# A change to a kernel

A Trainium2 kernel in Tile. Each change is traced through the code before it is run; then its result is given, and at the end why.

## The inputs

From the reference program:

~~~python
kernel_name = 'mk_conv_seq_d1_conv_nhwc128_f3ea0d'
~~~

The reference program's inputs, by name, type and shape:

~~~text
x: float32 [2, 256, 128, 128]
L0_conv_ln_t_w: float32 [128]
L0_conv_ln_t_b: float32 [128]
L0_conv_t_wi: float32 [384, 128]
L0_conv_t_bi: float32 [384]
L0_conv_t_wo: float32 [128, 128]
L0_conv_t_bo: float32 [128]
L0_conv_ln_f_w: float32 [128]
L0_conv_ln_f_b: float32 [128]
L0_conv_f_wi: float32 [384, 128]
L0_conv_f_bi: float32 [384]
L0_conv_f_wo: float32 [128, 128]
L0_conv_f_bo: float32 [128]
L0_conv_ln_n_w: float32 [128]
L0_conv_ln_n_b: float32 [128]
L0_conv_w1: float32 [512, 128]
L0_conv_b1: float32 [512]
L0_conv_w2: float32 [128, 512]
L0_conv_b2: float32 [128]
~~~

## The kernel

This version passes the check below. Parts that the changes do not touch are left out, as marked.

~~~python
import math
from contextlib import ExitStack
from functools import partial
import concourse.bass as bass
import concourse.tile as tile
from concourse import mybir
from concourse.masks import make_identity
from concourse._compat import with_exitstack
F32 = mybir.dt.float32
BF16 = mybir.dt.bfloat16
I32 = mybir.dt.int32
AF = mybir.ActivationFunctionType
ALU = mybir.AluOpType
AX = mybir.AxisListType
PSUM = bass.MemoryType.PSUM
DRAM = bass.MemoryType.DRAM
P = 128
H = 4
D = 32
BAND = 16
EPS = 1e-5
NEG = -1e38
NT = 4
GA = 8
GB = 16
RUN = 32
SAFE = 30.0
LARGE = 1e20
EXP_SET = "natural_log_exp_and_others"
class Consts:
    pass
def load_constants(ctx, tc, x, t_wiT, t_woT, f_wiT, f_woT, w1T, w2T, cols, rows):
    nc = tc.nc
    B, T, FB, C = x.shape
    k = Consts()
    k.NI = w1T.shape[1] // P
    const = ctx.enter_context(tc.tile_pool(name="const", bufs=1))
    k.const = const
    k.cols = const.tile([P, 16], F32, name="cols_sb")
    nc.sync.dma_start(k.cols, cols)
    k.rows = const.tile([P, 3, C], F32, name="rows_sb")
    for i in range(3):
        nc.sync.dma_start(k.rows[:, i, :], rows[i : i + 1, :].partition_broadcast(P).squeeze(1))
    def weight(src, n, name):
        t = const.tile([P, n], F32, name=name)
        nc.scalar.dma_start(t, src)
        return t
# ... lines 48 to 50 left out
    k.w2T = const.tile([P, k.NI, C], F32, name="w2T_sb")
    nc.scalar.dma_start(k.w2T, w2T.rearrange("(j p) c -> p j c", p=P))
    k.ident = const.tile([P, P], F32, name="ident")
    make_identity(nc, k.ident)
    k.mhalf = const.tile([P, NT], F32, name="mhalf")
    nc.vector.memset(k.mhalf, -0.5)
    dram = ctx.enter_context(tc.tile_pool(name="dram", bufs=1, space=DRAM))
    k.x1 = [dram.tile([T, FB, C], F32, name=f"x1_{b}") for b in range(B)]
    return k
def shifted_path(tc, k, x, out):
    nc = tc.nc
    B, T, FB, C = x.shape
    NI = k.NI
    NC_T = T // P
    scale = 1.0 / math.sqrt(D)
    with ExitStack() as ctx:
        gconst = ctx.enter_context(tc.tile_pool(name="gconst", bufs=1))
        xpool = ctx.enter_context(tc.tile_pool(name="gx", bufs=3))
        work = ctx.enter_context(tc.tile_pool(name="gwork", bufs=3))
        small = ctx.enter_context(tc.tile_pool(name="gsmall", bufs=6))
        ps_s = ctx.enter_context(tc.tile_pool(name="gps_s", bufs=2, space=PSUM))
        ps = ctx.enter_context(tc.tile_pool(name="gps", bufs=4, space=PSUM))
        ident_b = gconst.tile([P, P], BF16, name="ident_b")
        nc.vector.tensor_copy(ident_b, k.ident)
        mask_t = gconst.tile([P, 3, P], BF16, name="mask_t")
# ... lines 76 to 81 left out
        mask_f = gconst.tile([P, NT, P], BF16, name="mask_f")
# ... lines 83 to 89 left out
        for i in (2, 7):
            t = gconst.tile([P, 1], F32, name=f"bqs{i}")
            nc.vector.tensor_scalar_mul(t, k.cols[:, i : i + 1], scale)
            bqs.append(t)
        def col(i):
            return k.cols[:, i : i + 1]
        def norm_transposed(src, w_col, b_col):
            stats = small.tile([P, NT, 6], F32, name="stats")
            mv = small.tile([P, NT, 2], F32, name="mv")
# ... lines 99 to 101 left out
            rstd = small.tile([P, NT], F32, name="rstd")
            nc.gpsimd.tensor_scalar(rstd, mv[:, :, 1], EPS, None, ALU.add)
            nc.gpsimd.tensor_tensor(rstd, rstd, k.mhalf, ALU.pow)
            xh = work.tile([P, NT, C], F32, name="xh")
            xp = ps.tile([P, NT * P], F32, name="xp", tag="ps")
# ... lines 107 to 111 left out
            xnT = work.tile([P, NT * P], F32, name="xnT")
            nc.scalar.activation(xnT, xp, AF.Identity, bias=col(b_col), scale=col(w_col))
            return xnT
        def attention(src, dst, which, banks, mask, exp_after):
# ... lines 116 to 118 left out
            qp = ps.tile([P, NT * P], F32, name="qp", tag="ps")
            nc.tensor.matmul(qp, wi[:, 0:C], xnT, start=True, stop=True)
            qT = work.tile([P, NT * P], F32, name="qT")
            nc.scalar.activation(qT, qp, AF.Identity, bias=bqs[which], scale=scale)
            kp = ps.tile([P, NT * P], F32, name="kp", tag="ps")
            nc.tensor.matmul(kp, wi[:, C : 2 * C], xnT, start=True, stop=True)
            kT = work.tile([P, NT * P], F32, name="kT")
            nc.scalar.activation(kT, kp, AF.Identity, bias=col(c0 + 3), scale=1.0)
            vp = ps.tile([P, NT, C], F32, name="vp", tag="ps")
# ... lines 128 to 131 left out
            v = work.tile([P, NT, C], F32, name="v")
            nc.vector.tensor_copy(v, vp)
            pT = {}
            for bi, (rows_, _) in enumerate(banks):
                nb = sum(len(ks) for _, _, ks in rows_)
                nr = len(rows_)
                for hp in range(H // 2):
                    sp = ps_s.tile([P, 2, 512], F32, name="sp")
# ... lines 140 to 153 left out
                    nmax = small.tile([P, 2, nr], F32, name="nmax")
# ... lines 155 to 165 left out
                    p = work.tile([P, 2, nb * P], F32, name="p", tag="p")
                    rsum = small.tile([P, 2, nr], F32, name="rsum")
# ... lines 168 to 192 left out
                    for j in range(2):
                        tp = ps.tile([P, 512], F32, name="tp", tag="ps")
# ... lines 195 to 198 left out
                        t = work.tile([P, nb * P], F32, name="pT", tag="pT", bufs=6)
# ... lines 200 to 204 left out
            op = ps.tile([P, NT * P], F32, name="op", tag="ps")
# ... lines 206 to 215 left out
            oT = work.tile([P, NT * P], F32, name="oT")
            nc.scalar.activation(oT, op, AF.Identity, bias=col(c0 + 4), scale=1.0)
            yp = ps.tile([P, NT, C], F32, name="yp", tag="ps")
# ... lines 219 to 223 left out
        def order_act(ins, after):
            if after is not None:
                tc.add_manual_dep(
                    ins.ins, after.name,
                    mybir.DependencyInfo(mybir.DependencyClass.NoSync, mybir.DependencyReason.DATA),
                    reason="activation tables",
                )
# ... lines 231 to 235 left out
        for b in range(B):
            xv = x[b].rearrange("(o p) f c -> p o f c", p=P)
            x1v = k.x1[b].rearrange("(o p) f c -> p o f c", p=P)
            for f0 in range(0, FB, GA):
                xt = xpool.tile([P, GA, NC_T, C], F32, name="xt", tag="x")
                for o in range(NC_T):
                    nc.sync.dma_start(xt[:, :, o, :], xv[:, o, f0 : f0 + GA, :])
                for g in range(0, GA, seq_per):
                    cur = xt[:, g : g + seq_per].rearrange("p f o c -> p (f o) c")
                    rd = work.tile([P, NT, C], F32, name="rd")
# ... lines 246 to 255 left out
        for b in range(B):
            x1v = k.x1[b].rearrange("t f c -> f t c")
            outv = out[b].rearrange("t f c -> f t c")
            for t0 in range(0, T, GB):
                xt = xpool.tile([P, GB, C], F32, name="xb", tag="x")
                nc.sync.dma_start(xt, x1v[:, t0 : t0 + GB, :])
                x2 = xpool.tile([P, GB, C], F32, name="x2", tag="x2", bufs=2)
# ... lines 263 to 271 left out
                for g in range(0, GB, NT):
                    cur = x2[:, g : g + NT, :]
                    xnT = norm_transposed(lambda i: cur[:, i, :], 10, 11)
                    hT = work.tile([P, NI, NT * P], F32, name="hT", bufs=2)
                    for j in range(NI):
                        hp_ = ps.tile([P, NT * P], F32, name="hp", tag="ps")
# ... lines 278 to 281 left out
                    res = work.tile([P, NT, C], F32, name="res")
# ... lines 283 to 285 left out
                    zp = ps.tile([P, NT, C], F32, name="zp", tag="ps")
                    for i in range(NT):
                        for j in range(NI):
# ... lines 289 to 291 left out
                            )
                    nc.vector.tensor_tensor(res, zp, res, ALU.add)
                    nc.sync.dma_start(outv[:, t0 + g : t0 + g + NT, :], res)
def fold(tc, k):
    nc = tc.nc
    const = k.const
    C = P
    scale = 1.0 / math.sqrt(D)
    def col(i):
        return k.cols[:, i : i + 1]
    k.ones = const.tile([P, P], F32, name="ones")
    nc.vector.memset(k.ones, 1.0)
    k.wf, k.wn, k.bq, k.orow = [], [], [], []
    tests = const.tile([P, 6], F32, name="tests")
    with tc.tile_pool(name="foldp", bufs=2) as fp, tc.tile_pool(name="foldps", bufs=1, space=PSUM) as pp:
        for a in range(2):
            c0 = 5 * a
            wi, wo = k.wiT[a], k.woT[a]
            bp = pp.tile([P, 2], F32, name="bp")
            nc.tensor.matmul(bp[:, 0:1], wi[:, 0:C], col(c0 + 1), start=True, stop=True)
            nc.tensor.matmul(bp[:, 1:2], wi[:, 2 * C : 3 * C], col(c0 + 1), start=True, stop=True)
            bq = const.tile([P, 1], F32, name=f"bq{a}")
            nc.vector.tensor_scalar(bq, bp[:, 0:1], col(c0 + 2), scale, ALU.add, ALU.mult)
            bv = fp.tile([P, 1], F32, name="bv")
            nc.vector.tensor_tensor(bv, bp[:, 1:2], col(c0 + 4), ALU.add)
            wf = const.tile([P, 3 * C], F32, name=f"wf{a}")
            nc.vector.tensor_scalar(wf[:, 0:C], wi[:, 0:C], col(c0), scale, ALU.mult, ALU.mult)
            nc.vector.tensor_scalar(wf[:, C : 3 * C], wi[:, C : 3 * C], col(c0), None, ALU.mult)
            wn = const.tile([P, C], F32, name=f"wn{a}")
            nc.vector.tensor_scalar(wn, wo, -1.0, None, ALU.mult)
            bvb = fp.tile([P, P], F32, name="bvb")
            nc.vector.tensor_scalar(bvb, k.ones, bv, None, ALU.mult)
            op = pp.tile([P, C], F32, name="op")
            nc.tensor.matmul(op, bvb, wo, start=True, stop=True)
            orow = const.tile([P, C], F32, name=f"orow{a}")
            nc.vector.tensor_tensor(orow, op, k.rows[:, a, :], ALU.add)
            brp = pp.tile([1, P], F32, name="brp")
            nc.tensor.matmul(brp, bq, k.ident, start=True, stop=True)
            br = fp.tile([1, P], F32, name="br")
            nc.vector.tensor_copy(br, brp)
            gq = pp.tile([P, P], F32, name="gq")
            nc.tensor.matmul(gq, wf[:, 0:C], wf[:, 0:C], start=True, stop=False)
            nc.tensor.matmul(gq, br, br, start=False, stop=True)
            gk = pp.tile([P, P], F32, name="gk")
            nc.tensor.matmul(gk, wf[:, C : 2 * C], wf[:, C : 2 * C], start=True, stop=True)
            gs = fp.tile([P, P], F32, name="gs")
            nc.vector.tensor_copy(gs, gq)
            nc.vector.tensor_tensor(gs, gk, gs, ALU.mult)
            for h in range(H):
                r = slice(h * D, (h + 1) * D)
                nc.vector.tensor_reduce(tests[r, 3 * a : 3 * a + 1], gs[r, r], AX.X, ALU.add)
            for j, w in ((1, wf[:, 2 * C : 3 * C]), (2, wo)):
                sq = fp.tile([P, P], F32, name="sq")
                nc.vector.tensor_tensor(sq, w, w, ALU.mult)
                nc.vector.tensor_reduce(tests[:, 3 * a + j : 3 * a + j + 1], sq, AX.X, ALU.add)
            k.wf.append(wf)
            k.wn.append(wn)
            k.bq.append(bq)
            k.orow.append(orow)
        b1p = pp.tile([P, k.NI], F32, name="b1p")
# ... lines 352 to 355 left out
        k.b1 = const.tile([P, k.NI], F32, name="b1")
        nc.vector.tensor_tensor(k.b1, b1p, k.cols[:, 12 : 12 + k.NI], ALU.add)
        k.w1f = const.tile([P, k.NI * P], F32, name="w1f")
        nc.vector.tensor_scalar(k.w1f, k.w1T, col(10), None, ALU.mult)
        tp = pp.tile([P, 6], F32, name="tp")
        nc.tensor.matmul(tp, k.ones, tests, start=True, stop=True)
        ok = fp.tile([P, 6], F32, name="ok")
# ... lines 363 to 369 left out
        allok = fp.tile([P, 1], F32, name="allok")
        nc.vector.tensor_reduce(allok, ok, AX.X, ALU.min)
        flag = const.tile([P, 1], I32, name="flag")
        nc.vector.tensor_copy(flag, allok)
    return nc.values_load(flag[0:1, 0:1], min_val=0, max_val=1)
def by_rows(t):
    return t.rearrange("p (t i q) -> p i t q", i=NT, q=D)
def by_tile(t):
    return t.rearrange("p (i t q) -> p i t q", i=NT, q=D)
class Group:
    def __init__(self, path, src, dst, before=None, store=None):
        self.path, self.src, self.dst = path, src, dst
        self.before, self.store = before, store
    def load(self):
        if self.before is not None:
            self.before()
    def bias(self):
        pass
    def statistics(self):
        path, vector = self.path, self.path.vector
        self.mv = path.small.tile([P, NT, 2], F32, name="mv", bufs=16)
        stats = path.small.tile([P, NT, 6], F32, name="stats")
        for i in range(NT):
            vector.bn_stats(stats[:, i, :], self.src()[:, i, :])
        for i in range(NT):
            vector.bn_aggr(self.mv[:, i, :], stats[:, i, :])
    def root(self):
        path, gpsimd = self.path, self.path.gpsimd
        self.rstd = path.small.tile([P, NT], F32, name="rstd", bufs=16)
        gpsimd.tensor_scalar(self.rstd, self.mv[:, :, 1], EPS, None, ALU.add)
        gpsimd.tensor_tensor(self.rstd, self.rstd, path.k.mhalf, ALU.pow)
    def root_by_scalar(self):
        path, vector = self.path, self.path.vector
        var = self.mv[:, :, 1]
        ln = path.small.tile([P, NT], F32, name="lnv")
        path.scalar.activation(ln, var, AF.Ln, bias=path.eps)
        y = path.small.tile([P, NT], F32, name="y")
        path.scalar.activation(y, ln, AF.Exp, scale=-0.5)
        t = path.small.tile([P, NT], F32, name="vy")
        vector.scalar_tensor_tensor(t, var, EPS, y, ALU.add, ALU.mult)
        vector.scalar_tensor_tensor(t, t, -0.5, y, ALU.mult, ALU.mult)
        self.rstd = path.small.tile([P, NT], F32, name="rstd", bufs=16)
        vector.scalar_tensor_tensor(self.rstd, t, 1.5, y, ALU.add, ALU.mult)
    def normalize(self):
        path, vector = self.path, self.path.vector
        self.xh = path.work.tile([P, NT, P], F32, name="xh", bufs=2)
        for i in range(NT):
            vector.tensor_scalar(
                self.xh[:, i, :], self.src()[:, i, :], self.mv[:, i, 0:1], self.rstd[:, i : i + 1],
                ALU.subtract, ALU.mult,
            )
    def turn(self):
        path = self.path
        z = path.work.tile([P, H, P], F32, name="z", bufs=2)
        path.vector.transpose(
            z.rearrange("p c (t q) -> p c t q", q=D), self.xh.rearrange("p t (c q) -> p c t q", q=D)
        )
        self.turned = path.dram.tile([H, D, NT, P], F32, name="turned")
        for i in range(NT):
            path.nc.sync.dma_start(self.turned[:, :, i, :].rearrange("c a x -> a c x"), z[rows_of(i)])
    def fetch(self):
        path = self.path
        self.xnT = path.work.tile([P, NT * P], F32, name="xnT")
        path.nc.sync.dma_start(self.xnT, self.turned.rearrange("c a i x -> (c a) (i x)"))
    def first_half(self):
        pass
    def first_function(self):
        pass
    def first_mask(self):
        pass
    def second_half(self):
        pass
    def second_function(self):
        pass
    def second_mask(self):
        pass
    def queries_keys(self):
        pass
    def take_query(self):
        pass
    def take_key(self):
        pass
    def values(self):
        pass
    def take_values(self):
        pass
    def weigh(self):
        pass
    def invert(self):
        pass
    def divide(self):
        pass
    def output(self):
        pass
    def finish(self):
        pass
class Attention(Group):
    which = None
    place = {}
    def bias(self):
        self.path.gpsimd.tensor_tensor(
            self.dst(), self.src(), self.path.k.orow[self.which].unsqueeze(1).to_broadcast([P, NT, P]), ALU.add
        )
    def queries_keys(self):
        path = self.path
        wf = path.k.wf[self.which]
        self.qp = path.bank([P, NT * P], "qp", self.place.get("qp"))
        product(path, self.qp, wf[:, 0:P], self.xnT)
        self.kp = path.bank([P, NT * P], "kp", self.place.get("kp"))
        product(path, self.kp, wf[:, P : 2 * P], self.xnT)
    def take_query(self):
        path = self.path
        self.qT = path.work.tile([P, NT * P], F32, name="qT")
        path.scalar.activation(self.qT, self.qp, AF.Identity, bias=path.k.bq[self.which], scale=1.0)
    def take_key(self):
        path = self.path
        self.kT = path.work.tile([P, NT * P], F32, name="kT")
        path.scalar.copy(self.kT, self.kp)
    def values(self):
        path = self.path
        wv = path.k.wf[self.which][:, 2 * P : 3 * P]
        self.vp = path.bank([P, NT, P], "vp", self.place.get("vp"))
        for i in range(NT):
            product(path, self.vp[:, i], self.xnT[:, i * P : (i + 1) * P], wv)
    def take_values(self):
        path = self.path
        self.v = path.work.tile([P, NT, P], F32, name="v", bufs=4)
        path.scalar.copy(self.v, self.vp)
    def invert(self):
        path = self.path
        ln = path.work.tile([P, NT * P], F32, name="ln", bufs=2)
        path.scalar.activation(ln, self.rp, AF.Ln)
        self.r0 = path.work.tile([P, NT * P], F32, name="r0", bufs=2)
        path.scalar.activation(self.r0, ln, AF.Exp, scale=-1.0)
    def invert_exactly(self):
        self.r0 = None
        self.r = self.path.work.tile([P, NT * P], F32, name="ln", bufs=2)
        self.path.vector.reciprocal(self.r, self.rp)
    def divide(self):
        path, vector = self.path, self.path.vector
        if self.r0 is None:
            self.oT = path.work.tile([P, NT * P], F32, name="oT", bufs=2)
            u = path.work.tile([P, NT * P], F32, name="u", bufs=2)
            vector.tensor_tensor(by_rows(u), by_tile(self.op), by_tile(self.r), ALU.mult)
            vector.tensor_scalar(self.oT, u, -1.0, None, ALU.mult)
            return
        t = path.work.tile([P, NT * P], F32, name="t", bufs=2)
        vector.tensor_tensor(by_rows(t), by_tile(self.rp), by_tile(self.r0), ALU.mult)
        u = path.work.tile([P, NT * P], F32, name="u", bufs=2)
        vector.tensor_tensor(by_rows(u), by_tile(self.op), by_tile(self.r0), ALU.mult)
        self.oT = path.work.tile([P, NT * P], F32, name="oT", bufs=2)
        vector.scalar_tensor_tensor(self.oT, t, 2.0, u, ALU.subtract, ALU.mult)
    def output(self):
        path = self.path
        self.yp = path.bank([P, NT, P], "yp", self.place.get("yp"))
        for i in range(NT):
            product(path, self.yp[:, i], self.oT[:, i * P : (i + 1) * P], path.k.wn[self.which])
    def finish(self):
        self.path.vector.tensor_tensor(self.dst(), self.yp, self.dst(), ALU.add)
        if self.store is not None:
            self.store()
def rows_of(h):
    return slice(h * D, (h + 1) * D)
def product(path, out, weights, x):
    if not path.by_columns:
        path.tensor.matmul(out, weights, x, start=True, stop=True)
        return
    for c in range(P // D):
        path.tensor.matmul(out[rows_of(c)], weights[:, rows_of(c)], x, start=True, stop=True)
class OverTime(Attention):
    which = 0
    early, late = (1, 2), (0, 3)
    def first_tiles(self):
        path = self.path
        self.p0 = path.work.tile([P, 2, H, 2 * P], F32, name="p0", tag="p", bufs=3)
        self.s0 = {h: path.bank([P, 2, 2 * P], "sp", path.banks[f"a{h}"]) for h in range(H)}
    def second_tiles(self):
        path = self.path
        self.p1 = path.work.tile([P, 2, H, 2, P], F32, name="p1", tag="h", bufs=2)
        self.s1 = {h: path.bank([P, 2, P], "sp", path.banks[f"b{h}"]) for h in range(H)}
    def first_scores(self, h, s):
        r, a = rows_of(h), 2 * s * P
        self.path.tensor.matmul(
            self.s0[h][:, s], self.kT[r, a : a + P], self.qT[r, a : a + 2 * P], start=True, stop=True
        )
    def second_scores(self, h, s):
        r, a = rows_of(h), (2 * s + 1) * P
        self.path.tensor.matmul(
            self.s1[h][:, s], self.kT[r, a : a + P], self.qT[r, a : a + P], start=True, stop=True
        )
    def first_weights(self, heads):
        for h in heads:
            self.path.scalar.activation(self.p0[:, :, h], self.s0[h], AF.Exp)
    def second_weights(self, heads):
        for h in heads:
            self.path.scalar.activation(self.p1[:, :, h, 0], self.s1[h], AF.Exp)
    def mask(self, blk):
        path = self.path
        path.gpsimd.affine_select(
            out=blk, in_=blk, compare_op=ALU.is_ge, fill=path.zero, base=0,
            pattern=[[0, 2], [0, H], [1, P]], channel_multiplier=-1,
        )
    def mask_first(self):
        self.mask(self.p0[:, :, :, 0:P])
    def mask_second(self):
        self.mask(self.p1[:, :, :, 0])
    def add(self, engine, s):
        engine.tensor_tensor(self.p1[:, s, :, 1], self.p1[:, s, :, 0], self.p0[:, s, :, P : 2 * P], ALU.add)
    def weigh(self):
        path, v = self.path, self.v
        rp = path.bank([P, 2, 2, P], "rp", self.place.get("rp"))
        for n in range(2):
            for h in range(H):
                w = self.p1[:, :, h, 1] if n else self.p0[:, :, h, 0:P]
                path.tensor.matmul(rp[rows_of(h), :, n], path.k.ones[:, 0:D], w, start=True, stop=True)
        op = path.bank([P, 2, 2 * P], "op", self.place.get("op"))
        for s in range(2):
            for h in range(H):
                r = rows_of(h)
                path.tensor.matmul(op[r, s, :], v[:, 2 * s, r], self.p0[:, s, h], start=True, stop=False)
            for h in range(H):
                r = rows_of(h)
                path.tensor.matmul(
                    op[r, s, P : 2 * P], v[:, 2 * s + 1, r], self.p1[:, s, h, 0], start=False, stop=True
                )
        self.op = op.rearrange("p s q -> p (s q)")
        self.rp = rp.rearrange("p s n q -> p (s n q)")
def time_scores(old, new):
    if new is not None:
        new.first_tiles()
    if old is not None:
        old.second_tiles()
    for h, second, s in (
        (0, 1, 0), (1, 0, 0), (2, 0, 0), (3, 1, 0), (0, 1, 1), (3, 1, 1), (0, 0, 0), (3, 0, 0),
        (1, 0, 1), (2, 0, 1), (0, 0, 1), (3, 0, 1), (1, 1, 0), (2, 1, 0), (1, 1, 1), (2, 1, 1),
    ):
        if second and old is not None:
            old.second_scores(h, s)
        if not second and new is not None:
            new.first_scores(h, s)
class OverBands(Attention):
    which = 1
    by_vector = 1
    def scores(self, heads):
        path = self.path
        self.sp = {h: path.bank([P, NT * P], "sp") for h in heads}
        for i in range(NT):
            c = slice(i * P, (i + 1) * P)
            for h in heads:
                r = rows_of(h)
                path.tensor.matmul(self.sp[h][:, c], self.kT[r, c], self.qT[r, c], start=True, stop=True)
    def first_function(self):
        for h in range(H):
            self.path.scalar.activation(self.p[:, h].rearrange("p i q -> p (i q)"), self.sp[h], AF.Exp)
    def first_mask(self):
        path = self.path
        for h in range(H - self.by_vector):
            blk = self.p[:, h]
            for s in (1, -1):
                path.gpsimd.affine_select(
                    out=blk, in_=blk, compare_op=ALU.is_ge, fill=path.zero, base=BAND,
                    pattern=[[0, NT], [-s, P]], channel_multiplier=s,
                )
    def second_mask(self):
        path = self.path
        for h in range(H - self.by_vector, H):
            blk = self.p[:, h]
            path.vector.tensor_tensor(blk, blk, path.band.unsqueeze(1).to_broadcast([P, NT, P]), ALU.mult)
    def first_half(self):
        self.p = self.path.work.tile([P, H, NT, P], F32, name="pf", tag="p", bufs=3)
        self.scores(range(H))
    def weigh(self):
        path = self.path
        self.rp = path.bank([P, NT * P], "rp")
        for h in range(H):
            path.tensor.matmul(
                self.rp[rows_of(h), :], path.k.ones[:, 0:D], self.p[:, h].rearrange("p i q -> p (i q)"),
                start=True, stop=True,
            )
        self.op = path.bank([P, NT * P], "op")
        for i in range(NT):
            c = slice(i * P, (i + 1) * P)
            for h in range(H):
                r = rows_of(h)
                path.tensor.matmul(self.op[r, c], self.v[:, i, r], self.p[:, h, i, :], start=True, stop=True)
class FeedForward(Group):
    def bias(self):
        path = self.path
        path.gpsimd.tensor_tensor(
            self.dst(), self.src(), path.k.rows[:, 2:3, :].to_broadcast([P, NT, P]), ALU.add
        )
    def hidden(self, js):
        path = self.path
        for j in js:
            self.hp[j] = path.bank([P, NT * P], "hp")
            path.tensor.matmul(self.hp[j], path.k.w1f[:, j * P : (j + 1) * P], self.xnT, start=True, stop=True)
    def gelus(self, js):
        path = self.path
        for j in js:
            path.scalar.activation(
                by_rows(self.hT[:, j, :]), by_tile(self.hp[j]), AF.Gelu,
                bias=path.k.b1[:, j : j + 1], scale=1.0,
            )
    def first_half(self):
        self.hp = {}
        self.hT = self.path.work.tile([P, self.path.k.NI, NT * P], F32, name="hT", tag="h", bufs=2)
        self.hidden((0, 1))
    def first_function(self):
        self.gelus((0, 1))
    def second_half(self):
        self.hidden((2, 3))
    def second_function(self):
        self.gelus((2, 3))
    def weigh(self):
        path, NI = self.path, self.path.k.NI
        self.zp = path.bank([P, NT, P], "zp")
        for i in range(NT):
            for j in range(NI):
                path.tensor.matmul(
                    self.zp[:, i], self.hT[:, j, i * P : (i + 1) * P], path.k.w2T[:, j, :],
                    start=(j == 0), stop=(j == NI - 1),
                )
    def divide(self):
        self.path.vector.tensor_tensor(self.dst(), self.zp, self.dst(), ALU.add)
        self.store()
class InOrder:
    def __init__(self, tc, engine):
        self.tc, self.engine = tc, engine
    def __getattr__(self, name):
        emit = getattr(self.engine, name)
        def pinned(*args, **kwargs):
            return self.tc.keep_in_program_order(emit(*args, **kwargs))
        return pinned
class BoundedPath:
    def __init__(self, ctx, tc, k):
        self.tc, self.nc, self.k = tc, tc.nc, k
        self.xpool = ctx.enter_context(tc.tile_pool(name="xpool", bufs=3))
        self.work = ctx.enter_context(tc.tile_pool(name="work", bufs=3))
        self.small = ctx.enter_context(tc.tile_pool(name="small", bufs=6))
        self.ps = ctx.enter_context(tc.tile_pool(name="ps", bufs=1, space=PSUM))
        self.next_bank = 0
        self.banks = dict(zip(("a1", "a2", "b0", "b3", "a0", "a3", "b1", "b2"), range(8)))
        self.tensor, self.vector = InOrder(tc, tc.nc.tensor), InOrder(tc, tc.nc.vector)
        self.scalar, self.gpsimd = InOrder(tc, tc.nc.scalar), InOrder(tc, tc.nc.gpsimd)
        self.dram = ctx.enter_context(tc.tile_pool(name="turns", bufs=3, space=DRAM))
        self.zero = 0.0
        once = ctx.enter_context(tc.tile_pool(name="once", bufs=1))
        self.eps = once.tile([P, 1], F32, name="eps")
        tc.nc.vector.memset(self.eps, EPS)
        self.band = once.tile([P, P], F32, name="band")
        tc.nc.gpsimd.memset(self.band, 1.0)
        for s in (1, -1):
            tc.nc.gpsimd.affine_select(
                out=self.band, in_=self.band, compare_op=ALU.is_ge, fill=0.0, base=BAND,
                pattern=[[-s, P]], channel_multiplier=s,
            )
    def bank(self, shape, name, i=None):
        if i is None:
            i, self.next_bank = self.next_bank, (self.next_bank + 1) % 8
        return self.ps.tile(shape, F32, name=name, tag=f"ps{i}")
    @staticmethod
    def of_times(ap, i, f):
        o = ap.shape[0] // P
        return ap.rearrange("(o t q) f c -> o q t f c", o=o, q=D)[i % o][:, :, f]
    @staticmethod
    def of_bands(ap, a, n):
        return ap[a : a + n].rearrange("t (m q) c -> q (t m) c", q=D)
    def quad(self, held, name, bufs):
        held[name] = self.xpool.tile([P, NT, NT, P], F32, name=name, tag=name, bufs=bufs)
    def groups(self, x, out):
        nc, k = self.nc, self.k
        B, T, FB, C = x.shape
        NC_T = T // P
        for b in range(B):
            for f0 in range(0, FB, GA):
                held = {}
                def load(g, f0=f0, b=b, held=held):
                    if g == 0:
                        self.quad(held, "x", 4)
                    for i in range(2 * g, min(2 * g + 2, NT)):
                        f = f0 + i // NC_T * NT
                        nc.sync.dma_start(held["x"][rows_of(i)], self.of_times(x[b], i, slice(f, f + NT)))
                def store(g, f0=f0, b=b, held=held):
                    for i in range(NT if g % 2 else 0):
                        f = f0 + i // NC_T * NT + g
                        nc.sync.dma_start(
                            self.of_times(k.x1[b], i, slice(f - 1, f + 1)), held["res"][rows_of(i), :, g - 1 : g + 1]
                        )
                def part(name, g, held=held):
                    if name == "res" and name not in held:
                        self.quad(held, "res", 2)
                    return held[name][:, :, g]
                for g in range(NT):
                    yield OverTime(self, partial(part, "x", g), partial(part, "res", g), partial(load, g), partial(store, g))
        for b in range(B):
            for r0 in range(0, T, RUN):
                run = []
                for t0 in range(r0, r0 + RUN, GB):
                    held = {}
                    def load(g, t0=t0, b=b, held=held):
                        if g == 0:
                            self.quad(held, "x", 4)
                            self.quad(held, "x2", 2 * RUN // GB)
                        for i in range(2 * g, min(2 * g + 2, NT)):
                            nc.sync.dma_start(
                                held["x"][rows_of(i)].rearrange("q g t c -> q (g t) c"),
                                self.of_bands(k.x1[b], t0 + NT * i, NT),
                            )
                    def store(g, t0=t0, b=b, held=held):
                        for i in range(NT if g % 2 else 0):
                            nc.sync.dma_start(
                                self.of_bands(out[b], t0 + NT * i + g - 1, 2),
                                held["res"][rows_of(i), g - 1 : g + 1].rearrange("q g t c -> q (g t) c"),
                            )
                    def part(name, g, held=held):
                        if name == "res" and name not in held:
                            self.quad(held, "res", 2)
                        return held[name][:, g]
                    run += [(g, part, load, store) for g in range(NT)]
                for g, part, load, _ in run:
                    yield OverBands(self, partial(part, "x", g), partial(part, "x2", g), partial(load, g))
                for g, part, _, store in run:
                    yield FeedForward(self, partial(part, "x2", g), partial(part, "res", g), None, partial(store, g))
    def run(self, x, out):
        groups = list(self.groups(x, out))
        def do(n, *names):
            if 0 <= n < len(groups):
                for name in names:
                    getattr(groups[n], name)()
        def at(n, kind):
            return 0 <= n < len(groups) and isinstance(groups[n], kind)
        def do_at(n, kind, *names):
            if at(n, kind):
                do(n, *names)
        A = RUN // NT
        self.scalar.preload_act_table_set(EXP_SET)
        for n in range(-11, len(groups) + 2):
            feeds = [at(n - 2 + i, FeedForward) for i in range(5)]
            bands = [at(n - 2 + i, OverBands) for i in range(5)]
            turn = feeds[2] and bands[1]
            old, new = (groups[i] if at(i, OverTime) else None for i in (n, n + 1))
            self.by_columns = at(n - 1, Attention)
            do(n + 11, "load")
            if bands[2] and feeds[1]:
                self.scalar.preload_act_table_set(EXP_SET)
            do_at(n + 4, FeedForward, "root")
            do(n, "first_half", "first_function", "first_mask")
            if old is not None or new is not None:
                time_scores(old, new)
                b = self.banks
                Attention.place = dict(rp=b["b0"], op=b["b3"], yp=b["a1"], qp=b["a2"], kp=b["b1"], vp=b["b2"])
            else:
                Attention.place = {}
            if old is not None:
                old.second_weights(old.late)
            if new is not None:
                new.first_weights(new.early)
            if old is not None:
                old.second_weights(old.early)
                old.mask_second()
            if turn:
                do(n, "second_half", "second_function")
            do_at(n + 3, OverTime, "fetch")
            do_at(n + 2, OverBands, "fetch")
            do_at(n + 1, FeedForward, "fetch")
            do_at(n + 2, FeedForward, "normalize", "turn")
            do_at(n + 3, OverBands, "normalize", "turn")
            do_at(n + 4, OverTime, "normalize", "turn")
            do_at(n + 5, OverTime, "statistics")
            if bands[2]:
                do(n, "second_mask")
            do(n - 1, "weigh")
            do(n - 1, "invert_exactly" if turn else "invert")
            if new is not None:
                new.first_weights(new.late)
                new.mask_first()
            if old is not None:
                old.add(self.gpsimd, 0)
                old.add(self.vector, 1)
            if bands[2] or turn or old is not None:
                do(n - 2, "output", "finish")
            do(n - 1, "divide")
            do_at(n + 5, OverTime, "root_by_scalar")
            if at(n - 1, OverTime):
                do_at(n + A - 1, OverBands, "root_by_scalar")
            do_at(n + 5, FeedForward, "statistics")
            if not turn:
                do(n, "second_half", "second_function")
            if not bands[2]:
                do(n, "second_mask", "bias")
                do_at(n + A, OverBands, "bias")
                if at(n - 1, FeedForward) and at(n - 2, OverBands):
                    do_at(n + A - 1, OverBands, "statistics", "root")
                if not turn:
                    do_at(n + A, OverBands, "statistics")
                    if not at(n, OverTime):
                        do_at(n + A, OverBands, "root")
            do_at(n + 2, OverTime, "queries_keys", "take_query", "take_key")
            do_at(n + 1, OverBands, "queries_keys", "take_query", "take_key")
            if not bands[2] and not turn and old is None:
                do(n - 2, "output", "finish")
            do_at(n + 2, OverTime, "values", "take_values")
            do_at(n + 1, OverBands, "values", "take_values")
            if old is not None or new is not None:
                b = self.banks
                self.banks = dict(
                    a1=b["a1"], a2=b["a2"], b0=b["a0"], b3=b["a3"], a0=b["b0"], a3=b["b1"], b1=b["b3"], b2=b["b2"]
                )
def bounded_path(tc, k, x, out):
    with ExitStack() as ctx:
        BoundedPath(ctx, tc, k).run(x, out)
@with_exitstack
def conv_seq_kernel(
# ... lines 883 to 901 left out
def kernel(**inputs):
# ... lines 903 to 906 left out
    C = a["x"].shape[-1]
# ... lines 908 to 924 left out
    args = [
        nc.dram_tensor(k, v.shape, mybir.dt.from_np(v.dtype), kind="ExternalInput").ap()
        for k, v in arrays.items()
    ]
    args.append(nc.dram_tensor("out", a["x"].shape, F32, kind="ExternalOutput").ap())
    with tile.TileContext(nc, schedule_with_timeline_sim=True) as tc:
        conv_seq_kernel(tc, *args)
    r = run_bass_kernel_spmd(nc, [arrays], core_ids=[0])
    return r.results[0]["out"]
~~~

## The check

Each version is built for the chip and then run in the instruction-level simulator with its race detector on. The run must end, and the outputs must be finite and agree with the reference within bounds. A version can fail by a data race, a semaphore race, a deadlock, NaN or inf, wrong values, a read of memory that it has not written, or a refusal by the build. The simulator fills memory that was never written with NaN and refuses most reads of bytes that still belong to an earlier tile. Tile gives a tile its slot at its first write; tiles of one tag take their slots in the order in which the code first writes them, while other ready work may be reordered; a deadlock over slots is found when the kernel is built.

## Change 1, to the kernel above

~~~diff
--- before.py
+++ after.py
@@ -399,24 +399,28 @@
         gpsimd.tensor_scalar(self.rstd, self.mv[:, :, 1], EPS, None, ALU.add)
         gpsimd.tensor_tensor(self.rstd, self.rstd, path.k.mhalf, ALU.pow)
     def root_by_scalar(self):
-        path, vector = self.path, self.path.vector
-        var = self.mv[:, :, 1]
+        path = self.path
         ln = path.small.tile([P, NT], F32, name="lnv")
-        path.scalar.activation(ln, var, AF.Ln, bias=path.eps)
-        y = path.small.tile([P, NT], F32, name="y")
-        path.scalar.activation(y, ln, AF.Exp, scale=-0.5)
+        path.scalar.activation(ln, self.mv[:, :, 1], AF.Ln, bias=path.eps)
+        self.root0 = path.small.tile([P, NT], F32, name="root0")
+        path.scalar.activation(self.root0, ln, AF.Exp, scale=-0.5)
+    def refine(self):
+        path, gpsimd, y = self.path, self.path.gpsimd, self.root0
         t = path.small.tile([P, NT], F32, name="vy")
-        vector.scalar_tensor_tensor(t, var, EPS, y, ALU.add, ALU.mult)
-        vector.scalar_tensor_tensor(t, t, -0.5, y, ALU.mult, ALU.mult)
+        gpsimd.scalar_tensor_tensor(t, self.mv[:, :, 1], EPS, y, ALU.add, ALU.mult)
+        gpsimd.scalar_tensor_tensor(t, t, -0.5, y, ALU.mult, ALU.mult)
         self.rstd = path.small.tile([P, NT], F32, name="rstd", bufs=16)
-        vector.scalar_tensor_tensor(self.rstd, t, 1.5, y, ALU.add, ALU.mult)
+        gpsimd.scalar_tensor_tensor(self.rstd, t, 1.5, y, ALU.add, ALU.mult)
     def normalize(self):
         path, vector = self.path, self.path.vector
-        self.xh = path.work.tile([P, NT, P], F32, name="xh", bufs=2)
+        run, odd = P + 2, P + 1
+        xh = path.work.tile([P, NT * run], F32, name="xh", bufs=2)
+        self.xh = xh.rearrange("p (t w) -> p t w", w=run)[:, :, 0:P]
         for i in range(NT):
+            a = 1 if i == NT - 1 else 0
             vector.tensor_scalar(
-                self.xh[:, i, :], self.src()[:, i, :], self.mv[:, i, 0:1], self.rstd[:, i : i + 1],
-                ALU.subtract, ALU.mult,
+                xh[:, i * run - a : i * run - a + odd].rearrange("p (r w) -> p r w", r=3), self.src(i, a),
+                self.mv[:, i, 0:1], self.rstd[:, i : i + 1], ALU.subtract, ALU.mult,
             )
     def turn(self):
         path = self.path
@@ -513,12 +517,11 @@
             vector.tensor_tensor(by_rows(u), by_tile(self.op), by_tile(self.r), ALU.mult)
             vector.tensor_scalar(self.oT, u, -1.0, None, ALU.mult)
             return
-        t = path.work.tile([P, NT * P], F32, name="t", bufs=2)
-        vector.tensor_tensor(by_rows(t), by_tile(self.rp), by_tile(self.r0), ALU.mult)
+        vector.tensor_tensor(self.rp, self.rp, self.r0, ALU.mult)
         u = path.work.tile([P, NT * P], F32, name="u", bufs=2)
-        vector.tensor_tensor(by_rows(u), by_tile(self.op), by_tile(self.r0), ALU.mult)
+        vector.scalar_tensor_tensor(u, self.rp, 2.0, self.r0, ALU.subtract, ALU.mult)
         self.oT = path.work.tile([P, NT * P], F32, name="oT", bufs=2)
-        vector.scalar_tensor_tensor(self.oT, t, 2.0, u, ALU.subtract, ALU.mult)
+        vector.tensor_tensor(by_rows(self.oT), by_tile(self.op), by_tile(u), ALU.mult)
     def output(self):
         path = self.path
         self.yp = path.bank([P, NT, P], "yp", self.place.get("yp"))
@@ -619,8 +622,12 @@
                 r = rows_of(h)
                 path.tensor.matmul(self.sp[h][:, c], self.kT[r, c], self.qT[r, c], start=True, stop=True)
     def first_function(self):
+        path = self.path
+        for h in range(H - self.by_vector, H):
+            sp = self.sp[h].rearrange("p (i q) -> p i q", i=NT)
+            path.vector.tensor_tensor(sp, sp, path.band.unsqueeze(1).to_broadcast([P, NT, P]), ALU.add)
         for h in range(H):
-            self.path.scalar.activation(self.p[:, h].rearrange("p i q -> p (i q)"), self.sp[h], AF.Exp)
+            path.scalar.activation(self.p[:, h].rearrange("p i q -> p (i q)"), self.sp[h], AF.Exp)
     def first_mask(self):
         path = self.path
         for h in range(H - self.by_vector):
@@ -630,11 +637,6 @@
                     out=blk, in_=blk, compare_op=ALU.is_ge, fill=path.zero, base=BAND,
                     pattern=[[0, NT], [-s, P]], channel_multiplier=s,
                 )
-    def second_mask(self):
-        path = self.path
-        for h in range(H - self.by_vector, H):
-            blk = self.p[:, h]
-            path.vector.tensor_tensor(blk, blk, path.band.unsqueeze(1).to_broadcast([P, NT, P]), ALU.mult)
     def first_half(self):
         self.p = self.path.work.tile([P, H, NT, P], F32, name="pf", tag="p", bufs=3)
         self.scores(range(H))
@@ -717,10 +719,10 @@
         self.eps = once.tile([P, 1], F32, name="eps")
         tc.nc.vector.memset(self.eps, EPS)
         self.band = once.tile([P, P], F32, name="band")
-        tc.nc.gpsimd.memset(self.band, 1.0)
+        tc.nc.gpsimd.memset(self.band, 0.0)
         for s in (1, -1):
             tc.nc.gpsimd.affine_select(
-                out=self.band, in_=self.band, compare_op=ALU.is_ge, fill=0.0, base=BAND,
+                out=self.band, in_=self.band, compare_op=ALU.is_ge, fill=-1e30, base=BAND,
                 pattern=[[-s, P]], channel_multiplier=s,
             )
     def bank(self, shape, name, i=None):
@@ -736,6 +738,9 @@
         return ap[a : a + n].rearrange("t (m q) c -> q (t m) c", q=D)
     def quad(self, held, name, bufs):
         held[name] = self.xpool.tile([P, NT, NT, P], F32, name=name, tag=name, bufs=bufs)
+    @staticmethod
+    def longer(quad, i, a):
+        return quad.rearrange("p s t c -> p (s t c)")[:, i * P - a : (i + 1) * P + 1 - a]
     def groups(self, x, out):
         nc, k = self.nc, self.k
         B, T, FB, C = x.shape
@@ -755,9 +760,11 @@
                         nc.sync.dma_start(
                             self.of_times(k.x1[b], i, slice(f - 1, f + 1)), held["res"][rows_of(i), :, g - 1 : g + 1]
                         )
-                def part(name, g, held=held):
+                def part(name, g, i=None, a=0, held=held):
                     if name == "res" and name not in held:
                         self.quad(held, "res", 2)
+                    if i is not None:
+                        return self.longer(held[name], i * NT + g, a)
                     return held[name][:, :, g]
                 for g in range(NT):
                     yield OverTime(self, partial(part, "x", g), partial(part, "res", g), partial(load, g), partial(store, g))
@@ -781,9 +788,11 @@
                                 self.of_bands(out[b], t0 + NT * i + g - 1, 2),
                                 held["res"][rows_of(i), g - 1 : g + 1].rearrange("q g t c -> q (g t) c"),
                             )
-                    def part(name, g, held=held):
+                    def part(name, g, i=None, a=0, held=held):
                         if name == "res" and name not in held:
                             self.quad(held, "res", 2)
+                        if i is not None:
+                            return self.longer(held[name], g * NT + i, a)
                         return held[name][:, g]
                     run += [(g, part, load, store) for g in range(NT)]
                 for g, part, load, _ in run:
@@ -827,36 +836,31 @@
             if old is not None:
                 old.second_weights(old.early)
                 old.mask_second()
+                old.add(self.gpsimd, 0)
             if turn:
                 do(n, "second_half", "second_function")
             do_at(n + 3, OverTime, "fetch")
             do_at(n + 2, OverBands, "fetch")
             do_at(n + 1, FeedForward, "fetch")
+            do_at(n + 5, OverTime, "statistics")
             do_at(n + 2, FeedForward, "normalize", "turn")
             do_at(n + 3, OverBands, "normalize", "turn")
             do_at(n + 4, OverTime, "normalize", "turn")
-            do_at(n + 5, OverTime, "statistics")
-            if bands[2]:
-                do(n, "second_mask")
             do(n - 1, "weigh")
             do(n - 1, "invert_exactly" if turn else "invert")
             if new is not None:
                 new.first_weights(new.late)
                 new.mask_first()
             if old is not None:
-                old.add(self.gpsimd, 0)
                 old.add(self.vector, 1)
             if bands[2] or turn or old is not None:
                 do(n - 2, "output", "finish")
             do(n - 1, "divide")
-            do_at(n + 5, OverTime, "root_by_scalar")
-            if at(n - 1, OverTime):
-                do_at(n + A - 1, OverBands, "root_by_scalar")
             do_at(n + 5, FeedForward, "statistics")
             if not turn:
                 do(n, "second_half", "second_function")
             if not bands[2]:
-                do(n, "second_mask", "bias")
+                do_at(n, FeedForward, "bias")
                 do_at(n + A, OverBands, "bias")
                 if at(n - 1, FeedForward) and at(n - 2, OverBands):
                     do_at(n + A - 1, OverBands, "statistics", "root")
@@ -866,6 +870,10 @@
                         do_at(n + A, OverBands, "root")
             do_at(n + 2, OverTime, "queries_keys", "take_query", "take_key")
             do_at(n + 1, OverBands, "queries_keys", "take_query", "take_key")
+            do_at(n + 5, OverTime, "root_by_scalar", "refine")
+            if at(n - 1, OverTime):
+                do_at(n + A - 1, OverBands, "root_by_scalar", "refine")
+            do_at(n, OverTime, "bias")
             if not bands[2] and not turn and old is None:
                 do(n - 2, "output", "finish")
             do_at(n + 2, OverTime, "values", "take_values")
~~~

### Trace

1. The hunks in order.
 - `root_by_scalar` is split. It keeps `lnv` and a new `small` tag `root0`; a new `refine` does the Newton step on GpSimd (`vy`, `rstd`).
 - `normalize`: `xh` becomes `[P, 520]`, with output slices of 129 elements viewed as three by 43 and a source `self.src(i, a)`.
 - `divide`: writes `rp` (PSUM) in place, drops tag `t`, and permutes at the last product.
 - `OverBands.first_function`: adds `band` into PSUM for one head; `second_mask` is removed.
 - `band`: 0 inside, -1e30 outside.
 - `longer` and both `part` functions: new arguments `i`, `a`.
 - `run`: `add(self.gpsimd, 0)`, OverTime statistics, the roots and OverTime `bias` move; `second_mask` calls go.

2. Roots. Is every name written before it is read? `refine` reads `self.root0`, written by `path.scalar.activation(self.root0, ln, AF.Exp, scale=-0.5)`, and both calls name the pair "root_by_scalar", "refine". The mean and variance come from `statistics`. For OverTime group m, statistics and root both run at iteration m-5, statistics first, and `normalize` runs at m-4. For m = 0 that is -5, -5, -4, and the load was at -11. For an OverBands group, statistics run at m-8 and the root at m-7 when m-8 is OverTime; `normalize` comes at m-3. The paths that use `root` still set `rstd` themselves.

3. Is the GpSimd arithmetic legal and equal? All operands are `[P, NT]` fp32 in SBUF; PSUM is not touched. The formula is ((var+eps)·y·(-0.5)·y + 1.5)·y as before. The in-place `t, t` step and the next read are on one engine. The Trainium skill's GPSIMD Engine Reference warns that consecutive Pool instructions do not form a barrier between cores; here each partition reads only its own partition, and Tile adds the waits. The Trainium skill does not say whether this instruction form exists on GpSimd, so a small refusal risk stays.

4. `xh` indices, with run = 130 and odd = 129: i=0 writes 0..128, i=1 writes 130..258, i=2 writes 260..388, and i=3 with a=1 writes 389..517. There is no overlap and the end, 520, is not passed. `turn` reads t·130 .. t·130+127, so t=3 reads 390..517. With a=1 the source also starts one element early, so element 390 receives source element 0 of its row. Elements 129, 259, 518 and 519 are unwritten, and the view `[:, :, 0:P]` excludes them.

5. Source indices. `longer` flattens the quad to 2048 elements. OverTime passes `i * NT + g`, matching `held[name][:, :, g]`. For g=0, i=0: 0..128. For g=1, i=2 (index 9): 1152..1280. For g=3, i=3 (index 15, a=1): 1919..2047, the last legal element. OverBands and FeedForward pass `g * NT + i`, matching `held[name][:, g]`.

6. Are the extra bytes written? In OverTime the neighbour may be another group's row of the same `x` quad. `load` fills rows 0..63 at g=0 and 64..127 at g=1, all four groups at once, at iterations 4Q-11 and 4Q-10. Group 4Q is normalized at 4Q-4, so the quad is complete. In OverBands and FeedForward i=0..2 takes the first element of i+1 and i=3 takes the last of i=2, both inside group g. For FeedForward that part of `x2` was finished for the same band group, eight groups earlier: group m normalizes at m-2, and its band group m-8 finishes at m-6. The extra elements give values that nobody reads.

7. The output view is `[P, 3, 43]` while the input is `[P, 129]`. Does that shift elements? Both are contiguous and count 129 in the same order, so a stream pairs them one to one. By the Trainium skill's Advanced Engine Details, the 2x-2p mode needs major dimensions that are even or odd and equal; the views as written have 3 against 129, which likely explains the form. Whether the builder compares shapes or counts is shown by no printed line; this remains the main refusal risk.

8. `turn` rearranges the strided view with "p t (c q) -> p c t q". Only c·q is split, which is contiguous; t has step 130 in place of 128. All later dimensions stay inside one partition row.

9. `divide`. `rp` becomes rp·r0; `u` = (rp·r0 - 2)·r0; `oT` in row order = op·u, with both inputs under `by_tile`. Previously, oT = (t-2)·(op·r0), with `t` and `u` already permuted. The product and its sign are unchanged. Each instruction has one PSUM tensor input, and the PSUM write is fp32. ScalarE's `Ln` read of `rp` precedes the DVE write; they share a tile, so Tile orders them on that bank. The next matmul in the bank uses `start=True`, so no old bits matter. When `r0 is None` the branch returns before these lines.

10. Band head 3. `sp` viewed `[P, 4, 128]` plus broadcast `band`: 0 where |p-q| ≤ 16, otherwise -1e30 by either select. The DVE add is in place in one bank, between PE scores and the ScalarE `Exp`, as successive accesses of one tile. Exp of about -1e30 is 0, so this equals the former multiplication. Heads 0..2 still go through `first_mask`. No consumer of `band` wants the old 1/0 form, since `second_mask` is gone and the inherited one passes.

11. Can the new DVE add block its own producers? Scores at iteration n need `kT` and `qT` from iteration n-1. Their four banks were last used eight allocations earlier. A band iteration takes sp×4, rp, op, yp, qp, kp, vp, so next `sp0`, `sp1` follow `sp2`, `sp3`, and `sp2`, `sp3` follow `rp`, `op`, released in `divide` the iteration before. All are earlier in the written order, and allocation order is unchanged.

12. Moved calls. `old.add(self.gpsimd, 0)` reads `p1[:, 0, :, 0]`, masked in the line before, and `p0` of the old group, fully written in the previous iteration. `weigh` of that group is at n+1. OverTime `bias` still runs in iteration n, and `finish` at n+2 reads its `res`. The `res` slot of the quad two back was stored by iteration 4Q-3, before 4Q. The `x` slot loaded at iteration n last served groups up to n-2, whose bias is already written. FeedForward `bias` stays at n, and its `divide` is at n+1.

13. Space: `xh` grows by 32 bytes in each of two buffers, while `t` frees two of 2048 bytes; the `y` tag is only renamed.

14. Weighing. No wrong index, missing writer or cycle follows from the printed lines. The riskiest new access is the 129-element source with its one neighbouring element, closed by `longer` ending at 2047 and by whole-quad loads. What remains is builder acceptance of the unequal shapes and of the GpSimd form. The forecast is a pass, with a build refusal as the alternative.

Verdict before the run: it passes the check (chance of passing: 82 in 100).

### Result

The version was refused by the build.

~~~text
ValueError: I-266: Engine Pool is invalid for TensorScalarPtr instruction. Must be DVE. A scalar_tensor_tensor runs only on the Vector engine (DVE), and the compiler refuses the program. Use nc.vector.scalar_tensor_tensor
  line 812, in do_at: do(n, *names)
  line 807, in do: getattr(groups[n], name)()
  line 410, in refine: gpsimd.scalar_tensor_tensor(t, self.mv[:, :, 1], EPS, y, ALU.add, ALU.mult)
  line 703, in pinned: return self.tc.keep_in_program_order(emit(*args, **kwargs))
~~~

## Trying a fix

The build refuses line 410, `gpsimd.scalar_tensor_tensor(t, self.mv[:, :, 1], EPS, y, ALU.add, ALU.mult)` in `refine`: that instruction exists only on the Vector engine. The change moved all three Newton instructions to GpSimd under their old names, so the two later calls have the same fault; step 3 left the form as a risk only. No other printed `scalar_tensor_tensor` goes to GpSimd. The repair has to compute ((var+EPS)·y·(-0.5)·y + 1.5)·y with instructions GpSimd accepts. The passing kernel's `root` already runs `tensor_scalar` and `tensor_tensor` there, on the same shapes and dtype. Splitting the step into those keeps it off the Vector engine; changing the engine back would give up that part of the change.

~~~diff
--- before.py
+++ after.py
@@ -408,8 +408,10 @@
         path, gpsimd, y = self.path, self.path.gpsimd, self.root0
         t = path.small.tile([P, NT], F32, name="vy")
-        gpsimd.scalar_tensor_tensor(t, self.mv[:, :, 1], EPS, y, ALU.add, ALU.mult)
-        gpsimd.scalar_tensor_tensor(t, t, -0.5, y, ALU.mult, ALU.mult)
+        gpsimd.tensor_scalar(t, self.mv[:, :, 1], EPS, -0.5, ALU.add, ALU.mult)
+        gpsimd.tensor_tensor(t, t, y, ALU.mult)
+        gpsimd.tensor_tensor(t, t, y, ALU.mult)
+        gpsimd.tensor_scalar(t, t, 1.5, None, ALU.add)
         self.rstd = path.small.tile([P, NT], F32, name="rstd", bufs=16)
-        gpsimd.scalar_tensor_tensor(self.rstd, t, 1.5, y, ALU.add, ALU.mult)
+        gpsimd.tensor_tensor(self.rstd, t, y, ALU.mult)
     def normalize(self):
         path, vector = self.path, self.path.vector
~~~

No GpSimd `scalar_tensor_tensor` remains, and the five replacements give the same product: moving the factor -0.5 earlier is exact scaling. No tile or tag is added, and each partition reads only its own values. The two-operation `tensor_scalar` is new on GpSimd, a small risk. Construction stopped in `refine` at iteration -5, before the first `normalize`, so its output of three by 43 against an input of 129 is still untested and is the larger risk. A pass is likelier than another refusal. Chance of passing: 77 in 100.

The patched version passed the check.

The run confirms that the build accepts `tensor_scalar` with two operations on GpSimd, and the unequal shapes of `normalize`, and that the values agree within bounds; nothing was run on a chip. The patch cures the fault for the check and keeps the Newton step on GpSimd. It adds no ordering beyond the data dependences and the program order in which `InOrder` keeps the Pool instructions issued through it, but spends five Pool instructions where the change had three.

## Why change 1 failed

An engine accepts only its own instruction kinds: the build takes a `scalar_tensor_tensor` for the Vector engine alone, as its refusal states. Operand shapes, values and order play no part. `InOrder.__getattr__` passes the method name straight to the engine it wraps, so nothing there redirects the call. Before the change these three instructions stood on `vector`, which accepts them.

On a chip. The build refuses this version, so no program exists and nothing reaches a chip.

The trace in hindsight. Step 3 met the deciding line and let it go. It checked memory space, dtype and the order between cores, then left the instruction form as "a small refusal risk". Step 7 ranked the unequal shapes of `normalize` as the main refusal risk. The first build stopped before reaching those shapes; the run of the patched version shows that they are accepted. Step 14 named both risks and still forecast a pass.

What the printed code offered: every printed `scalar_tensor_tensor` in the passing kernel goes through `vector`, while `root` computes on `gpsimd` with `tensor_scalar` and `tensor_tensor`. That contrast points at the risk without proving the rule, which the build's engine check states. It also shows the form that a Newton step on GpSimd can take.

The arithmetic of step 3 and the indices of steps 4 to 6 hold.

To carry over. When a change moves an instruction to another engine, check that the engine accepts that instruction kind before checking its operands: `scalar_tensor_tensor` is accepted only on the Vector engine, although `tensor_scalar` and `tensor_tensor` stand on GpSimd in the same kernel.
